# A change to a kernel

A Trainium2 kernel in raw Bass. Each change is traced through the code before it is run; then its result is given, and at the end why.

## The inputs

The reference program's inputs, by name, type and shape:

~~~text
x: float32 [2, 128, 256]
ctx_1024: float32 [2, 2048, 128]
mask_BxS2_bf1: bool [2, 2048]
L0_xattn_Wq: float32 [256, 2048]
L0_xattn_Wk: float32 [128, 1024]
L0_xattn_Wv: float32 [128, 1024]
L0_xattn_Wo: float32 [2048, 256]
L0_attn_w_q: float32 [256, 2048]
L0_attn_w_kv: float32 [256, 1024]
L0_attn_w_dense: float32 [2048, 256]
L0_ffn_gate_w: float32 [256, 16]
L0_ffn_expert_bias: float32 [16]
L0_ffn_shared_gate_w: float32 [256, 128]
L0_ffn_shared_up_w: float32 [256, 128]
L0_ffn_shared_down_w: float32 [128, 256]
L0_ffn_experts_gate_up: float32 [16, 256, 256]
L0_ffn_experts_down: float32 [16, 128, 256]
~~~

## The kernel

This version passes the check below. Parts that the changes do not touch are left out, as marked.

~~~python
from contextlib import ExitStack
import concourse.bass as bass
from concourse import mybir
ALU = mybir.AluOpType
ACT = mybir.ActivationFunctionType
AX = mybir.AxisListType
F32 = mybir.dt.float32
F32R = mybir.dt.float32r
U8 = mybir.dt.uint8
P = 128
NEG = -1e38
EPS = 1e-5
def after(eng, sem, value):
    if not isinstance(value, int) or value > 0:
        eng.wait_ge(sem, value)
def perceiver_layer(nc, x, ctx_tokens, key_mask, xq_w, xk_w, xv_w, xo_w, sq_w, skv_w, sd_w,
                    gate_w, expert_bias, sh_gate_w, sh_up_w, sh_down_w, ex_gu_w, ex_down_w, out):
    B, T, H = x.shape
    _, KEYS, VIS = ctx_tokens.shape
    assert B == 2 and T == P and VIS == P and H == 2 * P
    HB = H // P
    XH = xq_w.shape[1] // P
    G = xk_w.shape[1] // P
    J = XH // G
    NBLK = KEYS // P
    CH = 512
    NCH = KEYS // CH
    SCALE = float(P) ** -0.5
    SH = sq_w.shape[1] // P
    R = skv_w.shape[1] // (2 * P)
    HR = SH // R
    E = gate_w.shape[1]
    F = ex_down_w.shape[1]
    RING = 4
    assert J == 2 and NCH == 4 and HR == 4 and F == P and E % RING == 0
    SPU = J * NCH
    STEPS = 2 * SPU
    LAG_T = SPU + 2
    LAG_A = LAG_T + 2
    NT = G * STEPS
    PTR = 4
# ... lines 42 to 52 left out
    with ExitStack() as stack:
        def sb(name, shape, dt=F32):
            return stack.enter_context(nc.sbuf_tensor(name, shape, dt))
        def sem(name):
            return stack.enter_context(nc.semaphore(name))
# ... lines 58 to 63 left out
        causal = sb("causal", [P, P])
# ... lines 65 to 112 left out
        wq2_hi, wq2_lo = parts_hi[:, 0:1024], parts_lo[:, 0:1024]
        wkv2_hi, wkv2_lo = parts_hi[:, 1024:1536], parts_lo[:, 1024:1536]
# ... lines 115 to 121 left out
        q2T = work[:, 0:1024].rearrange("p (h t) -> p h t", h=HR)
        k2T = work[:, 1024:1280]
        v2 = work[:, 1280:1536].rearrange("p (b d) -> p b d", b=B)
        p2 = work[:, 1536:2560].rearrange("p (b h k) -> p b h k", b=B, h=HR)
        p2T = work[:, 2560:3584].rearrange("p (b n) -> p b n", b=B)
        nm2 = work[:, 4608:4616].rearrange("p (b h) -> p b h", b=B)
# ... lines 128 to 131 left out
        bank = [stack.enter_context(nc.psum_tensor(f"bank{i}", [P, CH], F32)) for i in range(8)]
        S_BANK, PT_BANK, O_BANK = bank[0:2], bank[2:4], bank[4:6]
        WQK_BANK, QYO_BANK = bank[6], bank[7]
# ... lines 135 to 141 left out
        xnT_psum, xnT_hi_ready, xnT_ready = sem("xnT_psum"), sem("xnT_hi_ready"), sem("xnT_ready")
# ... lines 143 to 149 left out
        qk_psum, qk_hi_ready, qk_lo_ready = sem("qk_psum"), sem("qk_hi_ready"), sem("qk_lo_ready")
        scores, masked, negmax_ready, exps = sem("scores"), sem("masked"), sem("negmax_ready"), sem("exps")
        pT_psum, pT_hi_ready, pT_lo_ready = sem("pT_psum"), sem("pT_hi_ready"), sem("pT_lo_ready")
        av = sem("av")
        rden_step = sem("rden_step")
        oT_hi_ready, oT_ready, y_psum, yT_hi_ready, yT_ready, out_psum, added = (
            sem("oT_hi_ready"), sem("oT_ready"), sem("y_psum"), sem("yT_hi_ready"), sem("yT_ready"),
            sem("out_psum"), sem("added"))
        ld_wq2, ld_wkv2, ld_wd2 = sem("ld_wq2"), sem("ld_wkv2"), sem("ld_wd2")
        wq2_hi_ready, wkv2_hi_ready, wd2_hi_ready = sem("wq2_hi_ready"), sem("wkv2_hi_ready"), sem("wd2_hi_ready")
        wq2_ready, wkv2_ready, wd2_ready = sem("wq2_ready"), sem("wkv2_ready"), sem("wd2_ready")
        qa_psum, qb_psum, kv2_psum = sem("qa_psum"), sem("qb_psum"), sem("kv2_psum")
        qa_ready, qb_ready, k2_ready, v2_ready = sem("qa_ready"), sem("qb_ready"), sem("k2_ready"), sem("v2_ready")
        s2_psum, s2_masked, s2_negmax, s2_exps, s2_rden, s2_probs = (
            sem("s2_psum"), sem("s2_masked"), sem("s2_negmax"), sem("s2_exps"), sem("s2_rden"), sem("s2_probs"))
        p2T_psum, p2T_ready, c2_psum, c2_hi_ready, c2_ready, d2_psum, added2 = (
            sem("p2T_psum"), sem("p2T_ready"), sem("c2_psum"), sem("c2_hi_ready"), sem("c2_ready"),
            sem("d2_psum"), sem("added2"))
        ld_gate = sem("ld_gate")
        ld_gu = [sem(f"ld_gu{i}") for i in range(RING)]
        ld_dn = [sem(f"ld_dn{i}") for i in range(RING)]
        gate_split, gu_hi_ready, gu_ready = sem("gate_split"), sem("gu_hi_ready"), sem("gu_ready")
        logits, gate_exp, route_step = sem("logits"), sem("gate_exp"), sem("route_step")
        gu_psum, silu_ready, h_ready, down_psum, added3 = (
            sem("gu_psum"), sem("silu_ready"), sem("h_ready"), sem("down_psum"), sem("added3"))
# ... lines 175 to 177 left out
        def _(sp):
            sp.dma_start(resid[:], x_v).then_inc(ld_x, 16)
            def load_q(g):
                after(sp, wq_ready, g)
                sp.dma_start(wq[:], xq_v[g]).then_inc(ld_wq, 16)
                after(sp, wkT_psum, g)
                sp.dma_start(wk[:], xk_v[g]).then_inc(ld_wk, 16)
            def load_o(g):
                after(sp, wo_ready, g)
                sp.dma_start(wv[:], xv_v[g]).then_inc(ld_wv, 16)
                sp.dma_start(wo[:], xo_v[g]).then_inc(ld_wo, 16)
            def load_mask(b):
                sp.dma_start(mask8[:, b, :], key_mask[b:b + 1, :].broadcast_to([P, KEYS])).then_inc(ld_mask[b], 16)
            load_q(0)
            load_mask(0)
# ... lines 193 to 205 left out
            def load_qkv(r):
                after(sp, wq2_ready, r)
                sp.dma_start(wq2.rearrange("p (k e) -> p k e", k=HB), sq_v[r]).then_inc(ld_wq2, 16)
                after(sp, wkv2_ready, r)
                for i in range(2):
                    sp.dma_start(wkv2.rearrange("p (k s e) -> p k s e", k=HB, s=2)[:, :, i, :],
                                 skv_v[r, i]).then_inc(ld_wkv2, 16)
            def load_d(r):
                after(sp, wd2_ready, r)
                sp.dma_start(wd2.rearrange("p (h n) -> p h n", h=HR), sd_v[r]).then_inc(ld_wd2, 16)
            load_qkv(0)
            load_d(0)
# ... lines 218 to 228 left out
            def load_expert(i, s):
                m = RING * i + s
                sp.wait_ge(gu_ready, m - RING + 1)
                sp.dma_start(ring_gu[:, s], exgu_v[m - 1]).then_inc(ld_gu[s], 16)
                sp.wait_ge(down_psum, m - RING + 1)
                sp.dma_start(ring_dn[:, s, :], ex_down_w[m - 1]).then_inc(ld_dn[s], 16)
# ... lines 235 to 243 left out
        def _(pool):
            pool.memset(ident[:], 0.0).then_inc(consts, 1)
            pool.memset(causal[:], 0.0).then_inc(consts, 1)
            pool.memset(minus_half[:], -0.5).then_inc(consts, 1)
            pool.iota(rank[:, 0, :], [[-1, E]], base=E, channel_multiplier=0,
# ... lines 249 to 256 left out
            def power(b, n):
                pool.wait_ge(ln_stat, 3 * (B * n + b + 1))
                pool.tensor_tensor(rstd[:, b], var_eps[:, b], minus_half[:], ALU.pow).then_inc(ln_pow, 1)
            def rest(dst, src, hi, ready):
                pool.tensor_tensor(dst, src, hi.bitcast(F32), ALU.subtract).then_inc(ready, 1)
            def split_wq(g):
                flat = "p k e -> p (k e)"
                after(pool, q_psum, g)
                pool.wait_ge(ld_wq, 16 * (g + 1))
                pool.tensor_tensor(wq_hi[:].rearrange(flat), wq[:].rearrange(flat), ones[:],
                                   ALU.mult).then_inc(wq_hi_ready, 1)
                pool.wait_ge(wq_hi_ready, g + 1)
                rest(wq_lo[:].rearrange(flat), wq[:].rearrange(flat), wq_hi[:].rearrange(flat), wq_ready)
            def split_o(g):
                after(pool, out_psum, 2 * g)
                pool.wait_ge(ld_wv, 16 * (g + 1))
                pool.tensor_tensor(wv_hi[:], wv[:], ones[:, 0:P], ALU.mult).then_inc(wv_hi_ready, 1)
                pool.wait_ge(ld_wo, 16 * (g + 1))
                pool.tensor_tensor(wo_hi[:], wo[:], ones[:].rearrange("p (j n) -> p j n", j=J),
                                   ALU.mult).then_inc(wo_hi_ready, 1)
                pool.wait_ge(wv_hi_ready, g + 1)
                rest(wv_lo[:], wv[:], wv_hi[:], wv_ready)
                pool.wait_ge(wo_hi_ready, g + 1)
                rest(wo_lo[:], wo[:], wo_hi[:], wo_ready)
            def ctx_rest(b):
                pool.wait_ge(ctx_hi_ready, b + 1)
                rest(ctx_lo[:, b].rearrange("p i d -> p (i d)"), ctx_raw[:, b * KEYS:(b + 1) * KEYS],
                     ctx_hi[:, b].rearrange("p i d -> p (i d)"), ctx_lo_ready)
# ... lines 285 to 300 left out
            def split_qkv(r):
                pool.wait_ge(wq2_hi_ready, r + 1)
                rest(wq2_lo, wq2, wq2_hi, wq2_ready)
                pool.wait_ge(wkv2_hi_ready, r + 1)
                rest(wkv2_lo, wkv2, wkv2_hi, wkv2_ready)
            def split_d(r):
                pool.wait_ge(wd2_hi_ready, r + 1)
                rest(wd2_lo, wd2, wd2_hi, wd2_ready)
            def normalise(r):
                for b in range(B):
                    pool.wait_ge(s2_rden, 2 * r + b + 1)
                    pool.tensor_tensor(p2[:, b], p2[:, b], rd2[:, b].unsqueeze(2).broadcast_to([P, HR, P]),
                                       ALU.mult).then_inc(s2_probs, 1)
# ... lines 314 to 327 left out
            def split_expert(i, s):
                pool.wait_ge(gu_hi_ready, RING * i + s + 1)
                rest(gu_lo[:, s], ring_gu[:, s].rearrange("p k f -> p (k f)"), gu_hi[:, s], gu_ready)
# ... lines 331 to 341 left out
        def _(pe):
            def product(dst, w, x, start, stop):
                pe.matmul(dst, w[1], x[0], start=start, stop=False)
                pe.matmul(dst, w[0], x[1], start=False, stop=False)
                return pe.matmul(dst, w[0], x[0], start=False, stop=stop)
            def ctx_chunk(c):
                b, k = divmod(c, NCH)
                pe.wait_ge(ld_ctx[c], 16)
                if c == 0:
                    pe.wait_ge(consts, 6)
                if c >= 4:
                    pe.wait_ge(ctxT_lo_ready, c - 3)
                for i in range(4):
                    blk = b * NBLK + 4 * k + i
                    last = pe.transpose(bank[2 + c % 4][:, i * P:(i + 1) * P], ctx_raw[:, blk * P:(blk + 1) * P], ident[:])
                last.then_inc(ctxT_psum, 1)
            def xn_transpose(b, n, dst):
                pe.wait_ge(xn_ready, B * n + b + 1)
                for k in range(HB):
                    last = pe.transpose(dst[:, k * P:(k + 1) * P], xn[:, b, k * P:(k + 1) * P], ident[:])
                last.then_inc(xnT_psum, 1)
            def wk_transpose(g):
                pe.wait_ge(ld_wk, 16 * (g + 1))
                after(pe, qk_lo_ready, 2 * g)
                pe.transpose(WQK_BANK[:, 0:P], wk[:], ident[:]).then_inc(wkT_psum, 1)
            def q_project(g, j):
                if j == 0:
                    pe.wait_ge(wq_ready, g + 1)
                for k in range(HB):
                    cols = slice(j * P, (j + 1) * P)
                    last = product(QYO_BANK[:].rearrange("p (b j t) -> p j b t", b=B, j=J)[:, j],
                                   (wq_hi[:, k, cols], wq_lo[:, k, cols]),
                                   [v[:, k, :].rearrange("p (b t) -> p b t", b=B) for v in (xnT_hi, xnT_lo)],
                                   k == 0, k == HB - 1)
                if j == J - 1:
                    last.then_inc(q_psum, 1)
            def q_fold(g):
                pe.wait_ge(wkT_ready, g + 1)
                pe.wait_ge(q_ready, g + 1)
                product(WQK_BANK[:], (wkT_hi[:], wkT_lo[:]), (qT_hi[:], qT_lo[:]), True, True).then_inc(qk_psum, 1)
            def step(g, n, scores_on, trans_on, av_on, fold_on, out_on):
                N = STEPS * g + n
                if scores_on:
# ... lines 385 to 392 left out
                    pe.matmul(S_BANK[n % 2][:], qk_hi[:, b, j], ctxT_hi[:, b, keys],
                              start=False, stop=True).then_inc(scores, 1)
                if trans_on:
                    t = N - LAG_T
                    p, b = (n - LAG_T) % SPU, (n - LAG_T) // SPU % 2
                    if p in (0, SPU // 2):
                        pe.wait_ge(exps, 4 * (2 * g + (n - LAG_T) // SPU) + (3 if p == 0 else 4))
                    after(pe, pT_lo_ready, t - 1)
                    for i in range(2):
                        for j in range(J):
                            at = (i * J + j) * P
                            last = pe.transpose(PT_BANK[n % 2][:, at:at + P],
                                                probs[:, b, j, (2 * p + i) * P:(2 * p + i + 1) * P], ident[:])
                    last.then_inc(pT_psum, 1)
                if out_on and n in (5, 13):
                    u = 2 * (g - 1) + n // SPU
# ... lines 409 to 417 left out
                if out_on and n in (6, 14):
# ... lines 419 to 422 left out
                    for j in range(J):
                        rows = slice(j * T, (j + 1) * T)
                        last = product(QYO_BANK[:, j * H:(j + 1) * H], (yT_hi[:, rows], yT_lo[:, rows]),
                                       (wo_hi[:, j], wo_lo[:, j]), True, True)
                    last.then_inc(out_psum, 1)
                if av_on:
                    a = N - LAG_A
# ... lines 430 to 432 left out
                    for i in range(2):
# ... lines 434 to 437 left out
                        last = pe.matmul(dst, ctx_hi[:, b, blk], pT_hi[:, s, cols], start=False, stop=(blk == NBLK - 1))
                    last.then_inc(av, 1)
                if fold_on and n == 8:
                    wk_transpose(g + 1)
# ... lines 442 to 451 left out
            ctx_chunk(1)
            pe.wait_ge(xnT_ready, B)
            q_project(0, 0)
            q_project(0, 1)
# ... lines 456 to 458 left out
            for n in range(STEPS):
                if n % SPU < NCH:
                    pe.wait_ge(ctxT_lo_ready, n // SPU * NCH + n % SPU + 1)
                if n == LAG_A:
                    pe.wait_ge(ctx_lo_ready, 1)
                step(0, n, True, n >= LAG_T, n >= LAG_A, True, False)
                if n < NCH:
                    ctx_chunk(NCH + n)
            pe.wait_ge(ctx_lo_ready, B)
            with pe.Fori(1, G - 1) as g:
                for n in range(STEPS):
                    step(g, n, True, True, True, True, True)
            for n in range(STEPS):
                step(G - 1, n, True, True, True, False, True)
            for n in range(STEPS):
                step(G, n, False, n < LAG_T, n < LAG_A, False, True)
                if n == LAG_T:
                    xn_transpose(0, 1, WQK_BANK)
            pe.wait_ge(xnT_ready, B + 1)
            xn_transpose(1, 1, WQK_BANK)
            QA, QB, KV, D_BANK = bank[0], bank[1], bank[2], bank[7]
            SC, PC = bank[3:5], bank[5:7]
            XT = [(xnT_hi[:, k, :], xnT_lo[:, k, :]) for k in range(HB)]
            def queries2(r):
                pe.wait_ge(wq2_ready, r + 1)
                for dst, first, done in ((QA, 0, qa_psum), (QB, 2, qb_psum)):
                    for h in range(2):
                        for k in range(HB):
                            at = (k * HR + first + h) * P
                            last = product(dst[:, h * B * T:(h + 1) * B * T],
                                           (wq2_hi[:, at:at + P], wq2_lo[:, at:at + P]), XT[k],
                                           k == 0, k == HB - 1)
                    last.then_inc(done, 1)
            def keys_values2(r):
                pe.wait_ge(wkv2_ready, r + 1)
                after(pe, v2_ready, r)
                for k in range(HB):
                    at = 2 * k * P
                    product(KV[:, 0:B * T], (wkv2_hi[:, at:at + P], wkv2_lo[:, at:at + P]), XT[k],
                            k == 0, k == HB - 1)
                for b in range(B):
                    for k in range(HB):
                        at, rows = (2 * k + 1) * P, slice(b * T, (b + 1) * T)
                        last = product(KV[:, (B + b) * P:(B + b + 1) * P],
                                       (xnT_hi[:, k, rows], xnT_lo[:, k, rows]),
                                       (wkv2_hi[:, at:at + P], wkv2_lo[:, at:at + P]), k == 0, k == HB - 1)
                last.then_inc(kv2_psum, 1)
            def attend2(r):
                pe.wait_ge(v2_ready, r + 1)
                for b in range(B):
                    pe.wait_ge(p2T_ready, 2 * r + b + 1)
                    pe.matmul(PC[b][:], v2[:, b], p2T[:, b], start=True, stop=True).then_inc(c2_psum, 1)
            def dense2(r):
                pe.wait_ge(wd2_ready, r + 1)
                for b in range(B):
                    pe.wait_ge(c2_ready, 2 * r + b + 1)
                    for h in range(HR):
                        cols = slice(h * P, (h + 1) * P)
                        mm = product(D_BANK[:, b * H:(b + 1) * H], (c2_hi[:, b, cols], c2_lo[:, b, cols]),
                                     (wd2_hi[:, h * H:(h + 1) * H], wd2_lo[:, h * H:(h + 1) * H]),
                                     h == 0, h == HR - 1)
                mm.then_inc(d2_psum, 1)
            def group2(r, before, behind):
                pe.wait_ge(qa_ready, r + 1)
                pe.wait_ge(qb_ready, r + 1)
                pe.wait_ge(k2_ready, r + 1)
                for b in range(B):
                    for h in range(HR):
                        mm = pe.matmul(SC[b][:, h * P:(h + 1) * P], q2T[:, h, b * T:(b + 1) * T],
                                       k2T[:, b * T:(b + 1) * T], start=True, stop=True)
                    mm.then_inc(s2_psum, 1)
                if before:
                    attend2(r - 1)
                if behind:
                    queries2(r + 1)
                if before:
                    dense2(r - 1)
                if behind:
                    keys_values2(r + 1)
                for b in range(B):
                    pe.wait_ge(s2_probs, 2 * r + b + 1)
                    for h in range(HR):
                        mm = pe.transpose(PC[b][:, h * P:(h + 1) * P], p2[:, b, h], ident[:])
                    mm.then_inc(p2T_psum, 1)
            pe.wait_ge(xnT_ready, 2 * B)
            queries2(0)
            keys_values2(0)
            group2(0, False, True)
            with pe.Fori(1, R - 1) as r:
                group2(r, True, True)
            group2(R - 1, True, False)
            attend2(R - 1)
            dense2(R - 1)
            GU, DWN = bank[0:2], bank[3:5]
            for b in range(B):
                xn_transpose(b, 2, (bank[2], bank[5])[b])
            pe.wait_ge(xnT_ready, 3 * B)
            def gate_up(i, s):
                m = RING * i + s
                pe.wait_ge(gu_ready, m + 1)
                after(pe, h_ready, m - 1)
                for half in range(2):
                    for k in range(HB):
                        at = (2 * k + half) * F
                        mm = product(GU[s % 2][:, half * B * T:(half + 1) * B * T],
                                     (gu_hi[:, s, at:at + F], gu_lo[:, s, at:at + F]), XT[k], k == 0, k == HB - 1)
                mm.then_inc(gu_psum, 1)
            def down(i, s):
                m = RING * i + s
                pe.wait_ge(ld_dn[s], 16 * (i + 1))
                pe.wait_ge(h_ready, m + 1)
                after(pe, added3, B * (m - 1))
                for b in range(B):
                    mm = pe.matmul(DWN[s % 2][:, b * H:(b + 1) * H], hT[:, s % 2, b * T:(b + 1) * T],
                                   ring_dn[:, s, :], start=True, stop=True)
                mm.then_inc(down_psum, 1)
            gate_up(0, 0)
            pe.wait_ge(gate_split, 2)
            for b in range(B):
                rows = slice(b * T, (b + 1) * T)
                for k in range(HB):
                    for n, (xv, wv_) in enumerate(((xnT_lo, gatew_lo), (xnT_lo, gatew_hi),
                                                   (xnT_hi, gatew_lo), (xnT_hi, gatew_hi))):
                        mm = pe.matmul(bank[6][:, b * E:(b + 1) * E], xv[:, k, rows], wv_[:, k, :],
                                       start=(k == 0 and n == 0), stop=(k == HB - 1 and n == 3))
            mm.then_inc(logits, 1)
            for s in range(1, RING):
                gate_up(0, s)
# ... lines 587 to 598 left out
        def _(act):
# ... lines 600 to 603 left out
            def ctx_chunk(c):
                b, k = divmod(c, NCH)
                act.wait_ge(ctxT_psum, c + 1)
                act.activation(ctxT_hi[:, b, k * CH:(k + 1) * CH], bank[2 + c % 4][:], ACT.Copy).then_inc(ctxT_hi_ready, 1)
            def xnT_copy(b, n, src):
                act.wait_ge(xnT_psum, B * n + b + 1)
                act.activation(xnT_hi[:, :, b * T:(b + 1) * T], src[:, 0:HB * P].rearrange("p (k t) -> p k t", k=HB),
                               ACT.Copy).then_inc(xnT_hi_ready, 1)
            def wkT_copy(g):
                act.wait_ge(wkT_psum, g + 1)
                act.activation(wkT_hi[:], WQK_BANK[:, 0:P], ACT.Copy).then_inc(wkT_hi_ready, 1)
            def q_copy(g):
                act.wait_ge(q_psum, g + 1)
                act.activation(qT_hi[:], QYO_BANK[:], ACT.Copy).then_inc(q_hi_ready, 1)
            def fold_copy(g, b):
                if b == 0:
                    act.wait_ge(qk_psum, g + 1)
                else:
                    act.wait_ge(qk_lo_ready, 2 * g + 1)
                after(act, scores, STEPS * (g - 1) + SPU * (b + 1))
                act.activation(qk_hi[:, b].rearrange("p j t -> p (j t)"), WQK_BANK[:, b * J * T:(b + 1) * J * T],
                               ACT.Copy).then_inc(qk_hi_ready, 1)
            def exp_half(g, du, j, half):
                u = 2 * g + du
                b = du % 2
                if half == 0:
                    act.wait_ge(negmax_ready, 2 * u + j + 1)
                part = probs[:, b, j, half * (KEYS // 2):(half + 1) * (KEYS // 2)]
                act.activation(part, part, ACT.Exp, bias=negmax[:, b, j:j + 1], scale=SCALE,
                               accum_out=den[:, b, j, half:half + 1]).then_inc(exps, 1)
            EXPS = {1: (-1, 1, 0), 3: (-1, 1, 1), 5: (0, 0, 0), 7: (0, 0, 1),
                    9: (0, 1, 0), 11: (0, 1, 1), 13: (1, 0, 0), 15: (1, 0, 1)}
            def step(g, n, exp_on, trans_on, fold_on, fold2_on, out_on):
                t = STEPS * g + n - LAG_T
                if out_on and n in (4, 12):
                    u = 2 * (g - 1) + n // SPU
                    act.wait_ge(av, SPU * (u + 1))
                    act.activation(oT_hi[:], O_BANK[n // SPU][:, 0:J * T], ACT.Copy).then_inc(oT_hi_ready, 1)
                if out_on and n in (5, 13):
                    u = 2 * (g - 1) + n // SPU
                    act.wait_ge(y_psum, u + 1)
                    act.activation(yT_hi[:], QYO_BANK[:, 0:J * T], ACT.Copy).then_inc(yT_hi_ready, 1)
                if exp_on and n in EXPS:
                    exp_half(g, *EXPS[n])
                if trans_on:
                    after(act, av, t - PTR + 1)
                    act.wait_ge(pT_psum, t + 1)
                    act.activation(pT_hi[:, (n - LAG_T) % PTR], PT_BANK[n % 2][:], ACT.Copy).then_inc(pT_hi_ready, 1)
                if fold2_on and n == 0:
                    fold_copy(g, 1)
                if fold_on and n == 9:
                    wkT_copy(g + 1)
                if fold_on and n == 10:
                    q_copy(g + 1)
                if fold_on and n == 13:
                    fold_copy(g + 1, 0)
# ... lines 660 to 672 left out
                    if n == 1:
                        act.wait_ge(ld_mask[1], 16)
                        act.activation(mask_bias[:, 1].rearrange("p (i q) -> p i q", i=NBLK),
                                       mask8[:, 1].rearrange("p (q i) -> p i q", i=NBLK), ACT.Copy,
                                       bias=NEG, scale=-NEG).then_inc(mask1_ready, 1)
                else:
                    step(0, n, n >= 5, n >= LAG_T, True, True, False)
            with act.Fori(1, G - 1) as g:
                for n in range(STEPS):
                    step(g, n, True, True, True, True, True)
            for n in range(STEPS):
                step(G - 1, n, True, True, False, True, True)
            for n in range(STEPS):
                step(G, n, n < 5, n < LAG_T, False, False, True)
                if n == LAG_T:
                    xnT_copy(0, 1, WQK_BANK)
            xnT_copy(1, 1, WQK_BANK)
            QA, KV, PC = bank[0], bank[2], bank[5:7]
            def copy_qk(r):
                after(act, s2_psum, 2 * r)
                act.wait_ge(qa_psum, r + 1)
                act.activation(q2T[:, 0:2].rearrange("p h t -> p (h t)"), QA[:], ACT.Copy).then_inc(qa_ready, 1)
                act.wait_ge(kv2_psum, r + 1)
                act.activation(k2T, KV[:, 0:B * T], ACT.Copy).then_inc(k2_ready, 1)
            def exps2(r, b):
                act.wait_ge(s2_negmax, 2 * r + b + 1)
                for h in range(HR):
                    act.activation(p2[:, b, h], p2[:, b, h], ACT.Exp, bias=nm2[:, b, h:h + 1],
                                   accum_out=ds2[:, b, h:h + 1]).then_inc(s2_exps, 1)
            def copy_c(r):
                for b in range(B):
                    act.wait_ge(c2_psum, 2 * r + b + 1)
                    act.activation(c2_hi[:, b], PC[b][:], ACT.Copy).then_inc(c2_hi_ready, 1)
            def group2(r, before, behind):
                exps2(r, 0)
                if before:
                    copy_c(r - 1)
                exps2(r, 1)
                if behind:
                    copy_qk(r + 1)
                for b in range(B):
                    act.wait_ge(p2T_psum, 2 * r + b + 1)
                    act.activation(p2T[:, b], PC[b][:], ACT.Copy).then_inc(p2T_ready, 1)
            copy_qk(0)
            group2(0, False, True)
            with act.Fori(1, R - 1) as r:
                group2(r, True, True)
            group2(R - 1, True, False)
            copy_c(R - 1)
            GU = bank[0:2]
            for b in range(B):
                xnT_copy(b, 2, (bank[2], bank[5])[b])
            act.wait_ge(logits, 1)
            act.activation(route[:, 0].rearrange("p b e -> p (b e)"), bank[6][:, 0:B * E], ACT.Exp,
                           scale=-1.0).then_inc(gate_exp, 1)
            def silu(m, s):
                after(act, h_ready, m - 1)
                act.wait_ge(gu_psum, m + 1)
                act.activation(sg[:, s % 2], GU[s % 2][:, 0:B * T], ACT.Silu).then_inc(silu_ready, 1)
# ... lines 732 to 738 left out
        def _(dve):
            def norm_stats(b, n):
                o = 3 * (B * n + b)
                dve.bn_stats(stats[:, b, :], resid[:, b, :]).then_inc(ln_stat, 1)
                dve.wait_ge(ln_stat, o + 1)
                dve.bn_aggr(meanvar[:, b, :], stats[:, b, :]).then_inc(ln_stat, 1)
                dve.wait_ge(ln_stat, o + 2)
                dve.tensor_scalar(var_eps[:, b], meanvar[:, b, 1:2], EPS, None, ALU.add).then_inc(ln_stat, 1)
            def norm_apply(b, n):
                dve.wait_ge(ln_pow, B * n + b + 1)
                after(dve, xnT_psum, B * (n - 1) + b + 1)
                dve.tensor_scalar(xn[:, b, :], resid[:, b, :], meanvar[:, b, 0:1], rstd[:, b],
                                  ALU.subtract, ALU.mult).then_inc(xn_ready, 1)
            def xnT_rest(b, n, src):
                dve.wait_ge(xnT_hi_ready, B * n + b + 1)
                dve.tensor_tensor(xnT_lo[:, :, b * T:(b + 1) * T], src[:, 0:HB * P].rearrange("p (k t) -> p k t", k=HB),
                                  xnT_hi[:, :, b * T:(b + 1) * T].bitcast(F32), ALU.subtract).then_inc(xnT_ready, 1)
            def ctx_chunk(c):
                b, k = divmod(c, NCH)
                dve.wait_ge(ctxT_hi_ready, c + 1)
                cols = slice(k * CH, (k + 1) * CH)
                dve.tensor_tensor(ctxT_lo[:, b, cols], bank[2 + c % 4][:], ctxT_hi[:, b, cols].bitcast(F32),
                                  ALU.subtract).then_inc(ctxT_lo_ready, 1)
            def ctx_round(b):
                for k in range(NCH):
                    dve.wait_ge(ld_ctx[b * NCH + k], 16)
                dve.tensor_copy(ctx_hi[:, b].rearrange("p i d -> p (i d)"),
                                ctx_raw[:, b * KEYS:(b + 1) * KEYS]).then_inc(ctx_hi_ready, 1)
            def fold_rest(g, b):
                dve.wait_ge(qk_hi_ready, 2 * g + b + 1)
                dve.tensor_tensor(qk_lo[:, b].rearrange("p j t -> p (j t)"), WQK_BANK[:, b * J * T:(b + 1) * J * T],
                                  qk_hi[:, b].bitcast(F32).rearrange("p j t -> p (j t)"),
                                  ALU.subtract).then_inc(qk_lo_ready, 1)
            def rest_of(lo, src, hi, hi_ready, count, ready):
                dve.wait_ge(hi_ready, count + 1)
                dve.tensor_tensor(lo[:], src[:, 0:lo.shape[1]], hi[:].bitcast(F32), ALU.subtract).then_inc(ready, 1)
            def wkT_rest(g):
                rest_of(wkT_lo, WQK_BANK, wkT_hi, wkT_hi_ready, g, wkT_ready)
            def q_rest(g):
                rest_of(qT_lo, QYO_BANK, qT_hi, q_hi_ready, g, q_ready)
            def denominators(g, du):
                u, b = 2 * g + du, du % 2
                dve.wait_ge(exps, 4 * u + 4)
                dve.tensor_tensor(dsum[:, b], den[:, b, :, 0], den[:, b, :, 1], ALU.add).then_inc(rden_step, 1)
                dve.wait_ge(rden_step, 3 * u + 1)
                dve.reciprocal(dsum[:, b], dsum[:, b]).then_inc(rden_step, 1)
                dve.wait_ge(rden_step, 3 * u + 2)
                dve.scalar_tensor_tensor(rden[:, b], rmax[:, b, :, NCH - 1], NEG / 2, dsum[:, b],
                                         ALU.is_gt, ALU.mult).then_inc(rden_step, 1)
            def step(g, n, scores_on, trans_on, fold_on, fold2_on, rden_on, out_on):
                N = STEPS * g + n
                t = N - 1 - LAG_T
                if scores_on:
                    b, j, k = n // SPU, n % SPU // NCH, n % NCH
                    dve.wait_ge(scores, N + 1)
                    after(dve, masked, N)
                if trans_on:
                    dve.wait_ge(pT_hi_ready, t + 1)
                    dve.tensor_tensor(pT_lo[:, (n - 1 - LAG_T) % PTR], PT_BANK[(n - 1) % 2][:],
                                      pT_hi[:, (n - 1 - LAG_T) % PTR].bitcast(F32),
                                      ALU.subtract).then_inc(pT_lo_ready, 1)
                if scores_on:
                    keys = slice(k * CH, (k + 1) * CH)
                    dve.tensor_tensor_reduce(out=probs[:, b, j, keys], in0=S_BANK[n % 2][:], in1=mask_bias[:, b, keys],
                                             scale=1.0, scalar=(NEG if k == 0 else rmax[:, b, j, k - 1:k]),
                                             op0=ALU.add, op1=ALU.max,
                                             accum_out=rmax[:, b, j, k:k + 1]).then_inc(masked, 1)
                    if k == NCH - 1:
                        dve.wait_ge(masked, N + 1)
                        dve.tensor_scalar(negmax[:, b, j:j + 1], rmax[:, b, j, k:k + 1], -SCALE, None,
                                          ALU.mult).then_inc(negmax_ready, 1)
                if fold2_on and n == 1:
                    fold_rest(g, 1)
                if fold_on and n == 14:
                    fold_rest(g + 1, 0)
                if fold_on and n == 9:
                    wkT_rest(g + 1)
                if fold_on and n == 11:
                    q_rest(g + 1)
                if out_on and n in (4, 12):
                    u = 2 * (g - 1) + n // SPU
                    rest_of(oT_lo, O_BANK[n // SPU], oT_hi, oT_hi_ready, u, oT_ready)
                if out_on and n in (5, 13):
                    u = 2 * (g - 1) + n // SPU
                    rest_of(yT_lo, QYO_BANK, yT_hi, yT_hi_ready, u, yT_ready)
                if rden_on and n == 5:
                    denominators(g, -1)
                if rden_on and n == 13:
                    denominators(g, 0)
                if out_on and n in (6, 14):
                    b = n // SPU
                    u = 2 * (g - 1) + b
                    dve.wait_ge(out_psum, u + 1)
                    for j in range(J):
                        if j:
                            dve.wait_ge(added, 2 * u + 1)
                        dve.scalar_tensor_tensor(resid[:, b, :], QYO_BANK[:, j * H:(j + 1) * H], rden[:, b, j:j + 1],
                                                 resid[:, b, :], ALU.mult, ALU.add).then_inc(added, 1)
            def round_to(hi, raw, ready):
                dve.tensor_copy(hi, raw).then_inc(ready, 1)
            def round_q(r):
                after(dve, qb_psum, r)
                dve.wait_ge(ld_wq2, 16 * (r + 1))
                round_to(wq2_hi, wq2, wq2_hi_ready)
            def round_kv(r):
                after(dve, kv2_psum, r)
                dve.wait_ge(ld_wkv2, 32 * (r + 1))
                round_to(wkv2_hi, wkv2, wkv2_hi_ready)
            def round_d(r):
                after(dve, d2_psum, r)
                dve.wait_ge(ld_wd2, 16 * (r + 1))
                round_to(wd2_hi, wd2, wd2_hi_ready)
# ... lines 851 to 880 left out
            for n in range(STEPS):
                step(G, n, False, n <= LAG_T, False, False, n == 5, True)
                if n == 0:
                    dve.wait_ge(scores, NT)
                    round_q(0)
                if n == 2:
                    round_kv(0)
                if n == 3:
                    round_d(0)
                if n in (7, 15):
                    b = n // SPU
                    dve.wait_ge(added, 2 * (2 * (G - 1) + b + 1))
                    norm_stats(b, 1)
                if n in (8, 15):
                    norm_apply(n // SPU - (n == 8), 1)
                if n == LAG_T:
                    xnT_rest(0, 1, WQK_BANK)
            xnT_rest(1, 1, WQK_BANK)
            QB, KV, D_BANK = bank[1], bank[2], bank[7]
            SC, PC = bank[3:5], bank[5:7]
            def copy_qb(r):
                after(dve, s2_psum, 2 * r)
                dve.wait_ge(qb_psum, r + 1)
                dve.tensor_copy(q2T[:, 2:4].rearrange("p h t -> p (h t)"), QB[:]).then_inc(qb_ready, 1)
            def copy_v(r):
                after(dve, c2_psum, 2 * r)
                dve.wait_ge(k2_ready, r + 1)
                dve.tensor_copy(v2.rearrange("p b d -> p (b d)"), KV[:, B * P:2 * B * P]).then_inc(v2_ready, 1)
            def rest_c(r):
                for b in range(B):
                    dve.wait_ge(c2_hi_ready, 2 * r + b + 1)
                    dve.tensor_tensor(c2_lo[:, b], PC[b][:], c2_hi[:, b].bitcast(F32),
                                      ALU.subtract).then_inc(c2_ready, 1)
            def add2(r):
                dve.wait_ge(d2_psum, r + 1)
                rows = resid[:].rearrange("p b n -> p (b n)")
                dve.tensor_tensor(rows, D_BANK[:], rows, ALU.add).then_inc(added2, 1)
            def group2(r, before, behind, split):
                for b in range(B):
                    dve.wait_ge(s2_psum, 2 * r + b + 1)
                    dve.scalar_tensor_tensor(p2[:, b], SC[b][:].rearrange("p (h k) -> p h k", h=HR), SCALE,
                                             causal[:].unsqueeze(1).broadcast_to([P, HR, P]),
                                             ALU.mult, ALU.add).then_inc(s2_masked, 1)
                    dve.wait_ge(s2_masked, 2 * r + b + 1)
                    dve.tensor_reduce(nm2[:, b], p2[:, b], AX.X, ALU.max, negate=True).then_inc(s2_negmax, 1)
                copy_v(r)
                if before:
                    rest_c(r - 1)
                for b in range(B):
                    dve.wait_ge(s2_exps, HR * (2 * r + b + 1))
                    dve.reciprocal(rd2[:, b], ds2[:, b]).then_inc(s2_rden, 1)
                if split:
                    round_q(r + 2)
                if before:
                    add2(r - 1)
                if behind:
                    copy_qb(r + 1)
                if split:
                    round_kv(r + 2)
                if before:
                    round_d(r)
            copy_qb(0)
            round_q(1)
            round_kv(1)
            group2(0, False, True, True)
            with dve.Fori(1, R - 2) as r:
                group2(r, True, True, True)
            group2(R - 2, True, True, False)
            group2(R - 1, True, False, False)
            rest_c(R - 1)
            GU, DWN = bank[0:2], bank[3:5]
            def round_expert(m, s, fill):
                after(dve, gu_psum, m - RING + 1)
                dve.wait_ge(ld_gu[s], fill)
                dve.tensor_copy(gu_hi[:, s], ring_gu[:, s].rearrange("p k f -> p (k f)")).then_inc(gu_hi_ready, 1)
# ... lines 956 to 971 left out
            def wide(v):
                return v.broadcast_to([P, B, E])
            flow = [0]
            def chained(ins):
                flow[0] += 1
                ins.then_inc(route_step, 1)
                dve.wait_ge(route_step, flow[0])
# ... lines 979 to 997 left out
            def gated(m, s):
                after(dve, down_psum, m - 1)
                dve.wait_ge(silu_ready, m + 1)
                dve.tensor_tensor(hT[:, s % 2], GU[s % 2][:, B * T:2 * B * T], sg[:, s % 2],
                                  ALU.mult).then_inc(h_ready, 1)
            def add_expert(m, s):
                dve.wait_ge(down_psum, m + 1)
                for b in range(B):
                    dve.wait_ge(added3, B * (m - 1) + b + 1)
                    dve.scalar_tensor_tensor(resid[:, b, :], DWN[s % 2][:, b * H:(b + 1) * H],
                                             comb[:, b, bass.ds(m - 1, 1)], resid[:, b, :],
                                             ALU.mult, ALU.add).then_inc(added3, 1)
            def unit(i, s, rounds):
                m = RING * i + s
                gated(m, s)
                add_expert(m - 1, (s - 1) % RING)
                if rounds:
                    t = (s + 3) % RING
                    ahead = i + (s + 3) // RING
                    round_expert(m + 3, t, 16 * ahead + (32 if t == 0 else 16))
# ... lines 1018 to 1021 left out
            for b in range(B):
                dve.tensor_tensor(resid[:, b, :], DWN[0][:, b * H:(b + 1) * H], resid[:, b, :],
                                  ALU.add).then_inc(added3, 1)
            round_expert(4, 0, 48)
            for s in range(2, RING):
# ... lines 1027 to 1035 left out
_INS = ['x', 'ctx_1024', 'mask_BxS2_bf1', 'L0_xattn_Wq', 'L0_xattn_Wk', 'L0_xattn_Wv', 'L0_xattn_Wo',
# ... lines 1037 to 1039 left out
_OUTS = [((2, 128, 256), 'float32')]
def kernel(**inputs):
# ... lines 1042 to 1047 left out
    for name in _INS:
        a = _np.ascontiguousarray(inputs[name])
        arrays[f"in_{name}_dram"] = a
        args.append(nc.dram_tensor(f"in_{name}_dram", a.shape, _mybir.dt.from_np(a.dtype), kind="ExternalInput").ap())
    for i, (shape, dtype) in enumerate(_OUTS):
        dt = _mybir.dt.from_np(_np.dtype(dtype))
        args.append(nc.dram_tensor(f"out_{i}_dram", shape, dt, kind="ExternalOutput").ap())
# ... lines 1055 to 1059 left out
~~~

## The check

Each version is built for the chip and then run in the instruction-level simulator with its race detector on. The run must end, and the outputs must be finite and agree with the reference within bounds. A version can fail by a data race, a semaphore race, a deadlock, NaN or inf, wrong values, a read of memory that it has not written, or a refusal by the build. The simulator fills memory that was never written with NaN and refuses most reads of bytes that still belong to an earlier tile.

## Change 1, to the kernel above

~~~diff
--- before.py
+++ after.py
@@ -159,6 +159,8 @@
         wq2_hi_ready, wkv2_hi_ready, wd2_hi_ready = sem("wq2_hi_ready"), sem("wkv2_hi_ready"), sem("wd2_hi_ready")
         wq2_ready, wkv2_ready, wd2_ready = sem("wq2_ready"), sem("wkv2_ready"), sem("wd2_ready")
         qa_psum, qb_psum, kv2_psum = sem("qa_psum"), sem("qb_psum"), sem("kv2_psum")
+        first_q, first_kv, first_qk_ready, first_qb_ready = (
+            sem("first_q"), sem("first_kv"), sem("first_qk_ready"), sem("first_qb_ready"))
         qa_ready, qb_ready, k2_ready, v2_ready = sem("qa_ready"), sem("qb_ready"), sem("k2_ready"), sem("v2_ready")
         s2_psum, s2_masked, s2_negmax, s2_exps, s2_rden, s2_probs = (
             sem("s2_psum"), sem("s2_masked"), sem("s2_negmax"), sem("s2_exps"), sem("s2_rden"), sem("s2_probs"))
@@ -470,39 +472,38 @@
                     step(g, n, True, True, True, True, True)
             for n in range(STEPS):
                 step(G - 1, n, True, True, True, False, True)
-            for n in range(STEPS):
-                step(G, n, False, n < LAG_T, n < LAG_A, False, True)
-                if n == LAG_T:
-                    xn_transpose(0, 1, WQK_BANK)
-            pe.wait_ge(xnT_ready, B + 1)
-            xn_transpose(1, 1, WQK_BANK)
             QA, QB, KV, D_BANK = bank[0], bank[1], bank[2], bank[7]
             SC, PC = bank[3:5], bank[5:7]
             XT = [(xnT_hi[:, k, :], xnT_lo[:, k, :]) for k in range(HB)]
-            def queries2(r):
+            def queries2(r, cols, a_done, b_done):
                 pe.wait_ge(wq2_ready, r + 1)
-                for dst, first, done in ((QA, 0, qa_psum), (QB, 2, qb_psum)):
+                for dst, first, done in ((QA, 0, a_done), (QB, 2, b_done)):
                     for h in range(2):
                         for k in range(HB):
                             at = (k * HR + first + h) * P
-                            last = product(dst[:, h * B * T:(h + 1) * B * T],
-                                           (wq2_hi[:, at:at + P], wq2_lo[:, at:at + P]), XT[k],
-                                           k == 0, k == HB - 1)
+                            last = product(dst[:, h * B * T + cols.start:h * B * T + cols.stop],
+                                           (wq2_hi[:, at:at + P], wq2_lo[:, at:at + P]),
+                                           [v[:, cols] for v in XT[k]], k == 0, k == HB - 1)
                     last.then_inc(done, 1)
-            def keys_values2(r):
+            def keys_values2(r, cols, done):
                 pe.wait_ge(wkv2_ready, r + 1)
                 after(pe, v2_ready, r)
                 for k in range(HB):
                     at = 2 * k * P
-                    product(KV[:, 0:B * T], (wkv2_hi[:, at:at + P], wkv2_lo[:, at:at + P]), XT[k],
-                            k == 0, k == HB - 1)
-                for b in range(B):
+                    product(KV[:, cols], (wkv2_hi[:, at:at + P], wkv2_lo[:, at:at + P]),
+                            [v[:, cols] for v in XT[k]], k == 0, k == HB - 1)
+                for b in range(cols.start // T, cols.stop // T):
                     for k in range(HB):
                         at, rows = (2 * k + 1) * P, slice(b * T, (b + 1) * T)
                         last = product(KV[:, (B + b) * P:(B + b + 1) * P],
                                        (xnT_hi[:, k, rows], xnT_lo[:, k, rows]),
                                        (wkv2_hi[:, at:at + P], wkv2_lo[:, at:at + P]), k == 0, k == HB - 1)
-                last.then_inc(kv2_psum, 1)
+                last.then_inc(done, 1)
+            def scores2(r, b):
+                for h in range(HR):
+                    mm = pe.matmul(SC[b][:, h * P:(h + 1) * P], q2T[:, h, b * T:(b + 1) * T],
+                                   k2T[:, b * T:(b + 1) * T], start=True, stop=True)
+                mm.then_inc(s2_psum, 1)
             def attend2(r):
                 pe.wait_ge(v2_ready, r + 1)
                 for b in range(B):
@@ -522,27 +523,38 @@
                 pe.wait_ge(qa_ready, r + 1)
                 pe.wait_ge(qb_ready, r + 1)
                 pe.wait_ge(k2_ready, r + 1)
-                for b in range(B):
-                    for h in range(HR):
-                        mm = pe.matmul(SC[b][:, h * P:(h + 1) * P], q2T[:, h, b * T:(b + 1) * T],
-                                       k2T[:, b * T:(b + 1) * T], start=True, stop=True)
-                    mm.then_inc(s2_psum, 1)
+                for b in range(0 if before else 1, B):
+                    scores2(r, b)
                 if before:
                     attend2(r - 1)
                 if behind:
-                    queries2(r + 1)
+                    queries2(r + 1, both, qa_psum, qb_psum)
                 if before:
                     dense2(r - 1)
                 if behind:
-                    keys_values2(r + 1)
+                    keys_values2(r + 1, both, kv2_psum)
                 for b in range(B):
                     pe.wait_ge(s2_probs, 2 * r + b + 1)
                     for h in range(HR):
                         mm = pe.transpose(PC[b][:, h * P:(h + 1) * P], p2[:, b, h], ident[:])
                     mm.then_inc(p2T_psum, 1)
+            both, of = slice(0, B * T), [slice(b * T, (b + 1) * T) for b in range(B)]
+            for n in range(STEPS):
+                step(G, n, False, n < LAG_T, n < LAG_A, False, True)
+                if n == LAG_T:
+                    xn_transpose(0, 1, WQK_BANK)
+                if n == LAG_A - 1:
+                    pe.wait_ge(masked, NT)
+                    pe.wait_ge(xnT_ready, B + 1)
+                    queries2(0, of[0], first_q, first_q)
+                    keys_values2(0, of[0], first_kv)
+            pe.wait_ge(first_qk_ready, 2)
+            pe.wait_ge(first_qb_ready, 1)
+            scores2(0, 0)
+            xn_transpose(1, 1, WQK_BANK)
             pe.wait_ge(xnT_ready, 2 * B)
-            queries2(0)
-            keys_values2(0)
+            queries2(0, of[1], qa_psum, qb_psum)
+            keys_values2(0, of[1], kv2_psum)
             group2(0, False, True)
             with pe.Fori(1, R - 1) as r:
                 group2(r, True, True)
@@ -682,18 +694,21 @@
                     step(g, n, True, True, True, True, True)
             for n in range(STEPS):
                 step(G - 1, n, True, True, False, True, True)
-            for n in range(STEPS):
-                step(G, n, n < 5, n < LAG_T, False, False, True)
-                if n == LAG_T:
-                    xnT_copy(0, 1, WQK_BANK)
-            xnT_copy(1, 1, WQK_BANK)
             QA, KV, PC = bank[0], bank[2], bank[5:7]
+            def q_half(cols):
+                return QA[:].rearrange("p (h t) -> p h t", h=2)[:, :, cols]
             def copy_qk(r):
                 after(act, s2_psum, 2 * r)
                 act.wait_ge(qa_psum, r + 1)
                 act.activation(q2T[:, 0:2].rearrange("p h t -> p (h t)"), QA[:], ACT.Copy).then_inc(qa_ready, 1)
                 act.wait_ge(kv2_psum, r + 1)
                 act.activation(k2T, KV[:, 0:B * T], ACT.Copy).then_inc(k2_ready, 1)
+            def first_copy(b, q_done, kv_done, q_ready_, k_ready):
+                cols = slice(b * T, (b + 1) * T)
+                act.wait_ge(q_done, 1)
+                act.activation(q2T[:, 0:2, cols], q_half(cols), ACT.Copy).then_inc(q_ready_, 1)
+                act.wait_ge(kv_done, 1)
+                act.activation(k2T[:, cols], KV[:, cols], ACT.Copy).then_inc(k_ready, 1)
             def exps2(r, b):
                 act.wait_ge(s2_negmax, 2 * r + b + 1)
                 for h in range(HR):
@@ -704,7 +719,8 @@
                     act.wait_ge(c2_psum, 2 * r + b + 1)
                     act.activation(c2_hi[:, b], PC[b][:], ACT.Copy).then_inc(c2_hi_ready, 1)
             def group2(r, before, behind):
-                exps2(r, 0)
+                if before:
+                    exps2(r, 0)
                 if before:
                     copy_c(r - 1)
                 exps2(r, 1)
@@ -713,7 +729,15 @@
                 for b in range(B):
                     act.wait_ge(p2T_psum, 2 * r + b + 1)
                     act.activation(p2T[:, b], PC[b][:], ACT.Copy).then_inc(p2T_ready, 1)
-            copy_qk(0)
+            for n in range(STEPS):
+                step(G, n, n < 5, n < LAG_T, False, False, True)
+                if n == LAG_T:
+                    xnT_copy(0, 1, WQK_BANK)
+                if n == LAG_A:
+                    first_copy(0, first_q, first_kv, first_qk_ready, first_qk_ready)
+            xnT_copy(1, 1, WQK_BANK)
+            exps2(0, 0)
+            first_copy(1, qa_psum, kv2_psum, qa_ready, k2_ready)
             group2(0, False, True)
             with act.Fori(1, R - 1) as r:
                 group2(r, True, True)
@@ -834,6 +858,21 @@
                             dve.wait_ge(added, 2 * u + 1)
                         dve.scalar_tensor_tensor(resid[:, b, :], QYO_BANK[:, j * H:(j + 1) * H], rden[:, b, j:j + 1],
                                                  resid[:, b, :], ALU.mult, ALU.add).then_inc(added, 1)
+            QB, KV, D_BANK = bank[1], bank[2], bank[7]
+            SC, PC = bank[3:5], bank[5:7]
+            def first_qb(b, done, count, ready):
+                cols = slice(b * T, (b + 1) * T)
+                dve.wait_ge(done, count)
+                dve.tensor_copy(q2T[:, 2:4, cols],
+                                QB[:].rearrange("p (h t) -> p h t", h=2)[:, :, cols]).then_inc(ready, 1)
+            def scale2(r, b):
+                dve.wait_ge(s2_psum, 2 * r + b + 1)
+                dve.scalar_tensor_tensor(p2[:, b], SC[b][:].rearrange("p (h k) -> p h k", h=HR), SCALE,
+                                         causal[:].unsqueeze(1).broadcast_to([P, HR, P]),
+                                         ALU.mult, ALU.add).then_inc(s2_masked, 1)
+            def max2(r, b):
+                dve.wait_ge(s2_masked, 2 * r + b + 1)
+                dve.tensor_reduce(nm2[:, b], p2[:, b], AX.X, ALU.max, negate=True).then_inc(s2_negmax, 1)
             def round_to(hi, raw, ready):
                 dve.tensor_copy(hi, raw).then_inc(ready, 1)
             def round_q(r):
@@ -891,13 +930,17 @@
                     b = n // SPU
                     dve.wait_ge(added, 2 * (2 * (G - 1) + b + 1))
                     norm_stats(b, 1)
-                if n in (8, 15):
-                    norm_apply(n // SPU - (n == 8), 1)
+                if n == 8:
+                    norm_apply(0, 1)
                 if n == LAG_T:
                     xnT_rest(0, 1, WQK_BANK)
+                if n == LAG_A:
+                    first_qb(0, first_q, 2, first_qb_ready)
+            scale2(0, 0)
+            norm_apply(1, 1)
+            max2(0, 0)
             xnT_rest(1, 1, WQK_BANK)
-            QB, KV, D_BANK = bank[1], bank[2], bank[7]
-            SC, PC = bank[3:5], bank[5:7]
+            first_qb(1, qb_psum, 1, qb_ready)
             def copy_qb(r):
                 after(dve, s2_psum, 2 * r)
                 dve.wait_ge(qb_psum, r + 1)
@@ -916,13 +959,9 @@
                 rows = resid[:].rearrange("p b n -> p (b n)")
                 dve.tensor_tensor(rows, D_BANK[:], rows, ALU.add).then_inc(added2, 1)
             def group2(r, before, behind, split):
-                for b in range(B):
-                    dve.wait_ge(s2_psum, 2 * r + b + 1)
-                    dve.scalar_tensor_tensor(p2[:, b], SC[b][:].rearrange("p (h k) -> p h k", h=HR), SCALE,
-                                             causal[:].unsqueeze(1).broadcast_to([P, HR, P]),
-                                             ALU.mult, ALU.add).then_inc(s2_masked, 1)
-                    dve.wait_ge(s2_masked, 2 * r + b + 1)
-                    dve.tensor_reduce(nm2[:, b], p2[:, b], AX.X, ALU.max, negate=True).then_inc(s2_negmax, 1)
+                for b in range(0 if before else 1, B):
+                    scale2(r, b)
+                    max2(r, b)
                 copy_v(r)
                 if before:
                     rest_c(r - 1)
@@ -939,7 +978,6 @@
                     round_kv(r + 2)
                 if before:
                     round_d(r)
-            copy_qb(0)
             round_q(1)
             round_kv(1)
             group2(0, False, True, True)
~~~

### Trace

1. Hunks in order.
 - Four semaphores: `first_q`, `first_kv`, `first_qk_ready`, `first_qb_ready`.
 - PE: `queries2` and `keys_values2` take a column slice. `scores2` is factored out, and `group2` skips b=0 when `before` is false. The tail loop moves below, with a b=0 projection at n=11 into banks 0, 1 and 2, then `scores2(0, 0)` into bank 3.
 - ACT: `first_copy` at n=12; `exps2(0, 0)` leaves `group2(0)`; `copy_qk(0)` becomes `first_copy(1, ...)`.
 - DVE: `first_qb` at n=12 and after the loop; `scale2`/`max2` are split out; `norm_apply(1, 1)` moves behind `scale2(0, 0)`; `copy_qb(0)` is gone.

2. Constants: SPU=8, STEPS=16, LAG_T=10, LAG_A=12, NT=16G. In the tail, transposes run for n=0..9, the last being t=16G-1 into PT_BANK[1]=bank 3. Attention-value matmuls run for n=0..11. y and out products for the last unit are at n=13 and 14 in bank 7.

3. Are banks 0 and 1 free at n=11? Their last readers are the DVE `tensor_tensor_reduce` instructions, each incrementing `masked`. PE has `pe.wait_ge(masked, NT)`, so all have completed.

4. Is bank 2 free for `KV`? The last transpose there is at n=8 (t=16G-2). ACT reads it at n=8. DVE reads it at its n=9 after `pT_hi_ready`, and bank 3 at n=10. DVE then issues `xnT_rest(0, 1, WQK_BANK)` behind those reads, and its increment takes `xnT_ready` to 3. PE waits for `B + 1` = 3. The Trainium skill ("PSUM — Partial Sum Buffer") calls the VectorE queue strict FIFO, and "VectorE: DVE Perf Modes" describes a DRAIN before the next op, unless that op is not held. It also warns that this drain is no data-visibility fence for a same-engine read after write. Here the earlier accesses of concern are reads of banks 2 and 3, and `xnT_rest` additionally waits on ACT's `xnT_copy`. The PE wait at n=11 for the last pT is in the left-out lines of `step`; its data use, `pT_hi[:, s, cols]` of a=16G-1, needs the last copies anyway. The bank reads are ordered before the writes.

5. Does accumulation survive halving? QA for b=0 writes columns 0:128 and 256:384; each region closes both k steps before the next start. The b=1 pass starts on 128:256 and clears bits of the bank, not data, and no b=0 group remains open. KV: key columns 0:128 close, then value columns 256:384 close; b=1 uses 128:256 and 384:512. The completed halves remain intact.

6. Does a second-pass write meet a first-pass reader? ACT reads QA after `first_q` >= 1 and KV after `first_kv` >= 1, giving `first_qk_ready` = 2. DVE reads QB after `first_q` >= 2, giving `first_qb_ready` = 1. PE waits for 2 and 1 before `scores2(0, 0)` and thus before the b=1 pass. Between QA's increment and that point PE writes banks 1, 2 and 7, not bank 0.

7. Could `first_q` be met by the wrong increment? Both come from PE: QA first, QB second, and matmuls complete in program order. ACT at 1 needs QA and DVE at 2 needs QB. `first_qk_ready` is likewise ACT only, waited at its full value.

8. Operands of `scores2(0, 0)`: `q2T[:, h, 0:128]` for h=0,1 comes from ACT and for h=2,3 from DVE; `k2T[:, 0:128]` comes from ACT. All are covered by the waits in step 6. Bank 3 was cleared of readers in step 4. Shapes: `q_half(cols)` is [128, 2, 128], as is `q2T[:, 0:2, cols]`; the QB form matches. PSUM reads by ACT and DVE are legal.

9. Is `work` still live under another name at n=12? What it may overlap is in left-out lines. Transposes from `probs` and the attention-value matmuls precede `queries2` on PE, so `first_q` covers them. Overlap with oT, yT or wo storage cannot be read off; nothing printed indicates it.

10. Wait graph at n=11. PE needs `xnT_ready` 3: DVE n=10 needs ACT n=10, which needs the PE transpose at n=10, which needs `norm_apply(0, 1)` at DVE n=8. That needs Pool `power(0, 1)` and `added` from n=6. No item lies beyond PE n=11.

11. PE now also needs `wq2_ready` and `wkv2_ready` >= 1 at n=11. The roundings are at DVE n=0 and n=2. Pool's `split_qkv(0)` follows, but Pool's call order is left out. If it sat behind `power(1, 1)`, which needs DVE n=15 and PE n=14, a cycle would arise. The DVE order (roundings at 0, 2, 3, statistics at 7 and 15) is consistent with the splits coming first. The printed lines show no cycle.

12. After the loop. PE: `scores2(0, 0)`, `xn_transpose(1, 1)`, wait `xnT_ready` 4, b=1 pass. DVE: `norm_stats(1, 1)` at n=15, `scale2(0, 0)` on `s2_psum` 1, `norm_apply(1, 1)`, `max2`, `xnT_rest(1, 1)`, `first_qb(1)`. ACT: `xnT_copy(1, 1)`, `exps2(0, 0)`, `first_copy(1)`. `scale2` needs `scores2(0, 0)`, which waits for the ACT and DVE n=12 copies. The transpose needs `norm_apply`, ACT's copy needs the transpose, `exps2` needs `max2`, which DVE issues before `xnT_rest`. Each edge points backward.

13. WQK_BANK for `xn_transpose(1, 1)`: its b=0 contents were read before `xnT_ready` 3, which PE already awaited. The removed wait is therefore present at n=11. Projection of b=0 reads xnT columns 0:128 while b=1 later writes 128:256; they are disjoint.

14. Group 0 counts: `s2_psum`, `s2_masked` and `s2_negmax` each reach 1 outside and 2 in `group2(0)`; `s2_exps` reaches 4 then 8. For r>=1 `before` is true on all three engines, so two each. `qa_psum`, `qb_psum`, `kv2_psum`, `qa_ready`, `qb_ready` and `k2_ready` each get exactly 1 for r=0.

15. Weight reuse: `round_q(1)` waits `qb_psum` 1, now raised by the b=1 pass, after the b=0 pass on PE; `round_kv(1)` uses `kv2_psum` 1 likewise. `copy_v(0)` waits `k2_ready` 1, after all of KV is written and ACT has read it. `queries2(1, both, ...)` follows `qa_ready` and `qb_ready` 1.

16. Python names: `both` and `of` are bound before any call of `group2`; `scale2`, `max2` and the bank names precede use. `v[:, cols]` slices a two-dimensional view legally. `scores2(0, 1)` writes bank 4, whose last readers were at n=4.

17. Weighing. The riskiest new access is PE writing bank 2 and later bank 3 inside the tail, closed by `pe.wait_ge(xnT_ready, B + 1)`, together with `masked` at NT for banks 0 and 1. What stays open is Pool's order in left-out lines (a deadlock if adverse) and possible overlap of `work`. No printed line leads to a fault, so the forecast is a pass.

Verdict before the run: it passes the check (chance of passing: 82 in 100).

### Result

The version passed the check.

## Why change 1 passed

A near version deadlocked:

~~~text
DeadlockException: Deadlock detected!
simulate(): machine quiescent with 30 timeline(s) still parked — deadlock:
  core 0 I-119: parked on SemWait { wait: SyncWait { sync_type: semaphore, id: 167, ant_name: Some("wkv2_ready"), wait_mode: sem_ge_imm, wait_value: Some(1), wait_reg: None }, receive_overhead_ns: 0 }
  core 0 I-1332: parked on SemWait { wait: SyncWait { sync_type: semaphore, id: 123, ant_name: Some("xnT_ready"), wait_mode: sem_ge_imm, wait_value: Some(4), wait_reg: None }, receive_overhead_ns: 12 }
[cut]
~~~

From that version to this one:

~~~diff
--- before.py
+++ after.py
@@ -539,5 +539,4 @@
                         mm = pe.transpose(PC[b][:, h * P:(h + 1) * P], p2[:, b, h], ident[:])
                     mm.then_inc(p2T_psum, 1)
-            pe.wait_ge(xnT_ready, 2 * B)
             both, of = slice(0, B * T), [slice(b * T, (b + 1) * T) for b in range(B)]
             for n in range(STEPS):
~~~

The tail runs projections before the last transpose, so no PE wait may depend on work that PE issues after it. `xnT_ready` is 2 after the first norm. Its third increment needs `xn_transpose(0, 1, WQK_BANK)`, its fourth `xn_transpose(1, 1, WQK_BANK)`. The passing code waits for `B + 1` = 3 after the first of these, and for `2 * B` = 4 only after the second.

The near version also had `pe.wait_ge(xnT_ready, 2 * B)` ahead of the tail loop, before PE issued either transpose. The transposes that both increments need then lay behind the wait on PE's own in-order stream. The message shows `xnT_ready` parked at 4, likely this line.

The `wkv2_ready` wait at 1 is likely SP's `after(sp, wkv2_ready, r)` for r=1, a consequence. DVE at tail n=1 needs the copy of t=16G-10, which PE transposes at tail n=0, while `round_kv(0)` comes only after n=2.

Bank reuse is held by `pe.wait_ge(masked, NT)` for banks 0 and 1, and for banks 2 and 3 by the wait at 3, whose DVE increment follows the last bank reads in a queue that the Trainium skill ("PSUM — Partial Sum Buffer") calls strict FIFO. The deciding rule, that a wait cannot precede its own producers on one stream, comes from the code, and the message confirms it.

On a chip. No chip run of this version is shown, and a pass in the simulator leaves that open.

The trace in hindsight. The forecast was right. Steps 10, 12 and 13 decided it: they place the waits at 3 and 4 behind the transposes that feed them, which is exactly where the near version differs. Step 4 closes banks 2 and 3; step 3 closes banks 0 and 1. Step 11 rested on Pool's left-out call order and inferred it from DVE's order; step 9 left the `work` overlap open; step 4 set aside left-out lines of `step`. The simulator run settles the Pool-order deadlock and, for this checker, shows no race or wrong value from an overlap.

To carry over. When a tail loop is moved behind or mixed with later work in raw Bass, count each wait's value at its new place and check that the same engine has already issued everything the producer of that count needs.
